# A change to a kernel

A Trainium2 kernel in raw Bass. Each change is traced through the code before it is run; then its result is given, and at the end why.

## The inputs

From the reference program:

~~~python
kernel_name = 'mk_lm_tower_d1_tok_ids2048_r4_e46c6d'
~~~

The reference program's inputs, by name, type and shape:

~~~text
x: int32 [16, 256]
L0_tok_emb_table: float32 [128, 512]
L0_tok_norm_weight: float32 [512]
L0_tok_proj_weight: float32 [512, 512]
L0_attn_Wq: float32 [512, 512]
L0_attn_Wk: float32 [512, 512]
L0_attn_Wv: float32 [512, 512]
L0_attn_Wo: float32 [512, 512]
L0_attn_gamma: float32 [32]
L0_attn_beta: float32 [32]
L0_ffn_SU_ug: float32 [512]
L0_ffn_SU_dp: float32 [2048]
L0_ffn_Wscale_ug: float32 [4096]
L0_ffn_Wscale_dp: float32 [512]
L0_ffn_W_up: float32 [2048, 512]
L0_ffn_W_gate: float32 [2048, 512]
L0_ffn_W_down: float32 [512, 2048]
~~~

## The kernel

This version passes the check below. Parts that the changes do not touch are left out, as marked.

~~~python
from contextlib import ExitStack
import concourse.bass as bass
from concourse import mybir
ALU = mybir.AluOpType
ACT = mybir.ActivationFunctionType
AX = mybir.AxisListType
F32 = mybir.dt.float32
F16 = mybir.dt.float16
I32 = mybir.dt.int32
U32 = mybir.dt.uint32
P = 128
SLOTS = 32
W_TOP = 2.0 ** 12
V_TOP = 2.0 ** 10
A_TOP = 2.0 ** 10
# ... lines 16 to 33 stand in the diff
WO_AT = (18, 20, 22, 24)
X_LOW_AT = (20, 22, 24, 26)
X_MIX_AT = (23, 25, 27, 29)
# ... lines 37 to 49 stand in the diff
    return down_splits(s - 1)[i:i + 1]
def first(n):
    return isinstance(n, int) and n == 0
def tower(nc, x, emb, norm_w, proj_w, wq, wk, wv, wo, gamma, beta, su_ug, su_dp, wsc_ug, wsc_dp,
          w_up, w_gate, w_down, c_square, c_half, c_column, out):
    VOCAB, D = emb.shape
    BATCH, SEQ = x.shape
    DH = gamma.shape[0]
    H = D // DH
    INTER = w_up.shape[0]
    DC = D // P
    FT = INTER // P
    T = 512
    NB = BATCH * SEQ // T
    QUADS = H // 4
    GROUPS = 2 * INTER // 512
    UNITS = GROUPS * DC
# ... lines 67 to 77 left out
    with ctx:
        def sb(name, shape, dt=F32):
            return ctx.enter_context(nc.sbuf_tensor(name, shape, dt))
        def sem(name):
            return ctx.enter_context(nc.semaphore(name))
        h_table = nc.dram_tensor("h_table", [VOCAB, D], F32, kind="Internal").ap()
        wgu = sb("wgu", [P, GROUPS, 4, 2, DC, P], F16)
# ... lines 85 to 87 left out
        wo_t = sb("wo_t", [P, 2, DC, D], F16)
        c16 = sb("c16", [P, 640], F16)
        ident16, cum0, cum1 = c16[:, 0:128], c16[:, 128:384], c16[:, 384:512]
        iota_row = c16[:, 512:640]
        hada16 = sb("hada16", [P, P], F16)
# ... lines 93 to 98 left out
        oT = sb("oT", [P, QUADS, 2, T], F16)
        prod = sb("prod", [P, 2, T])
        x_mid = prod[:, 0, :]
        xn16 = prod[:, 1, :].bitcast(F16)
# ... lines 103 to 111 left out
        x16 = sg[:, :].bitcast(F16).rearrange("p (l d) -> p l d", l=2)
# ... lines 113 to 119 left out
        ve = sb("ve", [P, 4])
        rstd = sb("rstd", [P, 4])
# ... lines 122 to 126 left out
        vn = sb("vn", [P, 16])
# ... lines 128 to 132 left out
        HID = [words(hid[:, i // 2, 8 * (i % 2):8 * (i % 2) + 8, :].rearrange("p a b -> p (a b)")) for i in range(4)]
        GU = [words(wgu[:, n, :, :, :, :].rearrange("p a b c d -> p (a b c d)")) for n in range(GROUPS)]
        WD = [words(wd[:, i, :, :, :, :].rearrange("p q a b c -> p (q a b c)")) for i in range(DC)]
        OT, XT = [words(t[:, :, :, :].rearrange("p a b c -> p (a b c)")) for t in (oT, xT)]
        P16 = words(p16[:, :, :, :].rearrange("p a b c -> p (a b c)"))
        H1A, late = [h1[:, i, :, :].rearrange("p a b -> p (a b)") for i in range(2)]
        small_raw = [v.rearrange("p (a b) -> p a b", a=4) for v in (XT, P16, H1A, HID[2], HID[3])]
# ... lines 140 to 145 left out
        raw = [v.rearrange("p (i d) -> p i d", i=4) for v in GU]
        gb, stat = cnt[:, 0:64], cnt[:, 64:192]
# ... lines 148 to 153 stand in the diff
        eb, eb2, ssd, st4, red, ssw = [late[:, 1920 + 16 * i:1936 + 16 * i] for i in range(6)]
        banks = [ctx.enter_context(nc.psum_tensor(f"bank{i}", [P, 512], F32)) for i in range(8)]
        GATE, UP = banks[0:2], banks[2:4]
        Y = banks[0:4]
        PICK = banks[4:6]
        COUNT = banks[7]
        HEADS = [banks[6 + i][:, 0:8 * (DH + 1)].rearrange("p (i d) -> p i d", d=DH + 1) for i in range(2)]
        WOUT = banks[6:8]
# ... lines 162 to 168 stand in the diff
        ids_land idc_land hrow_land stored
        dve_step pool_step
        emb_ss emb_n t_ready t_copied vt_ready vt_copied proj_ready tok_ready x1_ready qk_ready v_ready
# ... lines 172 to 178 stand in the diff
        heads_ready den_done rden_done o_done oh_done ol_done o_flipped oT_done
        wo_ready h1_done bn_done mv_done ve_done rstd_done xs_done xa_done xm_done xh_done xl_done
        flip_ready xc_done xhada_ready xThi_done xT_done
        gate_ready up_ready silu_done a_done ah_done al_done y_ready y_done y_last_done""".split()
        S = {n: sem(n) for n in names}
        def column(n):
            return 4 * (n // 2) + FT * (n % 2)
        def unit_place(u):
            return 2 * (u // 8) + u % 2, u // 2 % 4
        def unit_raw(x):
            if x < UNITS:
                n, i = unit_place(x)
                return raw[n][:, i, :]
            v = x - UNITS
            return WD[DOWN_ORDER[v // 4]][:, 512 * (v % 4):512 * (v % 4) + 512]
        def unit_scale(x):
            if x < UNITS:
                n, i = unit_place(x)
                return rn[:, column(n) + i:column(n) + i + 1]
            dt = DOWN_ORDER[(x - UNITS) // 4]
            return wsd_s[:, dt:dt + 1]
        def unit_home(x):
            if x < UNITS:
                n, i = unit_place(x)
# ... lines 203 to 210 stand in the diff
            return v[:, :].rearrange("p (w c) -> p w c", w=2)[:, :, 4 * g:4 * g + 4]
# ... lines 212 to 214 left out
        def _(sp):
# ... lines 216 to 245 left out
            def load_ids_rows(n):
                sp.wait_ge(S["c_land"], 16)
                sp.wait_ge(S["onehotT_ready"], n)
                nc.sync.dma_start(ids_b[:, :], x_rows[n:n + 1, :].broadcast_to([P, T])).then_inc(S["ids_land"], 16)
            def load_ids_columns(n):
                sp.wait_ge(S["c_land"], 16)
# ... lines 252 to 265 stand in the diff
                sp.wait_ge(S["ol_done"], QUADS * n + q + 1)
                nc.sync.dma_start_transpose(oT[:, q, :, :].rearrange("p l (m t) -> p (l m) t", t=P),
                                            o16.rearrange("p l d -> p (l d)")).then_inc(S["oT_land"], 16)
            def x_turn(n, m):
                sp.wait_ge(S["xl_done"], 4 * n + m + 1)
                sp.wait_ge(S["xhada_ready"], 4 * n + m)
                nc.sync.dma_start_transpose(xn16.rearrange("p (k t) -> p k t", t=P),
                                            x16.rearrange("p l d -> p (l d)")).then_inc(S["xn_land"], 16)
            def block_io(b):
# ... lines 275 to 279 left out
                for m in range(4):
# ... lines 281 to 285 left out
                    if m < 3:
                        sp.wait_ge(S["y_done"], 3 * b + m + 1)
                    else:
                        sp.wait_ge(S["y_last_done"], b + 1)
                    nc.sync.dma_start(out_rows[b, m, :, :], o_out[m][:, :]).then_inc(S["stored"], 16)
                    if b + 1 < NB and m < 3:
# ... lines 292 to 300 stand in the diff
                if s in SUMS_AT:
                    o_turn(1, SUMS_AT.index(s))
            for b in range(NB):
                block_io(b)
            sp.wait_ge(S["stored"], 16 * 4 * NB)
            sp.wait_ge(S["h_stored"], 16)
        @block.gpsimd
        def _(pool):
# ... lines 309 to 314 left out
            def power(dst, src):
                return nc.gpsimd.tensor_tensor(dst, src, mhalf[:, 0:src.shape[1]], ALU.pow)
            def pair_power(g):
                pool.wait_ge(S["gu_rn"], g + 1)
                nc.gpsimd.tensor_tensor(pair_columns(rn, g), pair_columns(ss, g),
                                        mhalf[:, 0:8].rearrange("p (w c) -> p w c", w=2), ALU.pow).then_inc(S["gu_pow"], 1)
            def bound_power(i):
                pool.wait_ge(S["bound_low"], i + 1)
                power(red[:, 8 + i:9 + i], red[:, 4 + i:5 + i]).then_inc(S["bound_pow"], 1)
# ... lines 324 to 340 left out
            first_rows()
# ... lines 342 to 353 stand in the diff
                    pool.wait_ge(S["ph_done"], H * n + h + 1)
                    pair_of_head = p_pair(n, h)
                    nc.gpsimd.tensor_tensor(pair_of_head[:, 1, h % 4, :], prod[:, h % 2, :], pair_of_head[:, 0, h % 4, :],
# ... lines 357 to 363 stand in the diff
                    nc.gpsimd.tensor_tensor(o16[:, 1, :], wide[:, :], o16[:, 0, :], ALU.subtract)\
                        .then_inc(S["ol_done"], 1)
                if s in ROWS_AT and not first(n):
# ... lines 367 to 373 left out
                if s in wo_at:
                    m = wo_at.index(s)
                    pool.wait_ge(S["ve_done"], 4 * n + m + 1)
                    power(rstd[:, m:m + 1], ve[:, m:m + 1]).then_inc(S["rstd_done"], 1)
            def feed(b, s):
                if s < FT:
# ... lines 380 to 400 stand in the diff
                feed(b, s)
                if s == 0:
# ... lines 403 to 410 stand in the diff
                product(1, s)
# ... lines 412 to 422 left out
        def _(dve):
# ... lines 424 to 435 left out
            def pair_norm(g):
                dve.wait_ge(S["gu_ss"], 8 * g + 8)
                nc.vector.tensor_scalar(pair_columns(ss, g), pair_columns(ss, g), TINY, None, ALU.max).then_inc(S["gu_rn"], 1)
            def pair_scale(g):
                dve.wait_ge(S["gu_pow"], g + 1)
                link(power_of_two(pair_columns(rnp, g), pair_columns(rn, g)))
# ... lines 442 to 451 stand in the diff
                    dve.wait_ge(S["d_ss"], k + 4)
# ... lines 453 to 464 left out
            def bound_low(i):
                dve.wait_ge(S["bound_sum"], i + 1)
                nc.vector.tensor_scalar(red[:, 4 + i:5 + i], SUMS[:, i:i + 1], TINY, None, ALU.max)\
                    .then_inc(S["bound_low"], 1)
# ... lines 469 to 481 left out
            def half_scale(i):
                dve.wait_ge(S["bound_pow"], i + 1)
                c, cu = slice(8 * i, 8 * i + 8), slice(FT + 8 * i, FT + 8 * i + 8)
                link(power_of_two(gl[:, 6 + i:7 + i], red[:, 8 + i:9 + i]))
                link(nc.vector.tensor_scalar(kap[:, c], sc[:, cu], gl[:, 6 + i:7 + i], 2.0 ** 15, ALU.mult, ALU.mult))
                link(nc.vector.tensor_tensor(kap[:, c], kap[:, c], su_d[:, c], ALU.mult))
# ... lines 488 to 518 left out
            nc.vector.tensor_copy(hada16[:, :], hada).then_inc(S["hada16_ready"], 1)
# ... lines 520 to 588 left out
            def wo_terms():
                dve.wait_ge(S["wo_sq"], 4)
                nc.vector.reduce_sum(st4[:, 4:5], st4[:, 0:4], AX.X)
                link(nc.vector.reduce_max(st4[:, 6:7], vn[:, 8:12], AX.X))
                nc.vector.tensor_tensor(st4[:, 5:6], st4[:, 6:7], st4[:, 6:7], ALU.mult).then_inc(S["wo_scale"], 1)
            def wo_total():
                dve.wait_ge(S["wo_sum"], 1)
                link(nc.vector.tensor_scalar(red[:, 0:1], SUMS[:, 0:1], TINY, None, ALU.max))
                nc.vector.tensor_tensor(red[:, 2:3], SUMS[:, 1:2], red[:, 0:1], ALU.mult).then_inc(S["wo_scale"], 1)
            def wo_fit():
                dve.wait_ge(S["wo_scale"], 3)
                link(power_of_two(gl[:, 2:3], red[:, 3:4]))
                link(nc.vector.tensor_scalar(vn[:, 0:4], vn[:, 8:12], gl[:, 2:3], 2.0 ** 15, ALU.mult, ALU.mult))
                link(nc.vector.reciprocal(gl[:, 4:5], gl[:, 2:3]))
# ... lines 603 to 609 stand in the diff
                    i = H * n + s
# ... lines 611 to 617 left out
            def head_rows(n, q):
                i = QUADS * n + q
                dve.wait_ge(S["heads_ready"], i + 1)
                for k in range(2):
                    z = HEADS[k][:, :, DH:DH + 1].rearrange("p (m h) a -> p m (h a)", m=2)
                    last = nc.vector.tensor_tensor(zr[:, 2 * k:2 * k + 2, :], z,
# ... lines 624 to 636 left out
            def x_low(n, m):
                dve.wait_ge(S["xh_done"], 4 * n + m + 1)
                nc.vector.scalar_tensor_tensor(x16[:, 1, :], wide[:, :], rstd[:, m:m + 1], x16[:, 0, :],
                                               ALU.mult, ALU.subtract).then_inc(S["xl_done"], 1)
            def xT_low(n, m):
                dve.wait_ge(S["xThi_done"], 4 * n + m + 1)
                c = slice(m * P, (m + 1) * P)
                nc.vector.tensor_tensor(xT[:, 1, :, c], PICK[1][:, :].rearrange("p (k t) -> p k t", t=P), xT[:, 0, :, c],
                                        ALU.subtract).then_inc(S["xT_done"], 1)
# ... lines 646 to 664 left out
                nc.vector.tensor_scalar(ve[:, m:m + 1], mv[:, 1:2], 1e-5, None, ALU.add).then_inc(S["ve_done"], 1)
# ... lines 666 to 673 left out
            def attend(n, s):
# ... lines 675 to 680 left out
                if s in WO_AT:
                    row_sum(n, WO_AT.index(s))
                    row_norm(n, WO_AT.index(s))
# ... lines 684 to 701 stand in the diff
                    dve.wait_ge(S["silu_done"], i + 1)
# ... lines 703 to 707 left out
            def finish(b, m):
# ... lines 709 to 712 left out
                nc.vector.scalar_tensor_tensor(o_out[m][:, :], Y[m][:, :], k_d,
                                               h1[:, bass.ds(b % 2, 1), m, :].rearrange("p a d -> p (a d)"),
# ... lines 715 to 747 stand in the diff
                else:
# ... lines 749 to 795 left out
        def _(act):
            squares = {}
            def square_sum(dst, src, name, unused=sg[:, :], **kw):
                if squares:
                    act.wait_ge(S[squares["last"]], squares[squares["last"]])
                squares[name] = squares.get(name, 0) + 1
                squares["last"] = name
                out = unused if len(src.shape) == 2 else unused.rearrange("p (k d) -> p k d", d=src.shape[2])
                nc.scalar.activation(out, src, ACT.Square, accum_out=dst, **kw).then_inc(S[name], 1)
            def copy(dst, src, **kw):
                return nc.scalar.activation(dst, src, ACT.Copy, **kw)
            def gu_square(n, i):
                if i == 0:
                    act.wait_ge(S[f"gu_land{n}"], 16)
                if n == 4 and i == 0:
                    act.wait_ge(S["v_ready"], 1)
                square_sum(ss[:, column(n) + i:column(n) + i + 1], raw[n][:, i, :], "gu_ss",
                           unused=sg[:, :] if n < 4 else HID[1][:, 0:512])
            def down_square(j, i):
                dt = DOWN_ORDER[j]
                if i == 0:
# ... lines 817 to 837 stand in the diff
                             (su_b[:, :], rows(su_ug, D))):
# ... lines 839 to 859 left out
            for n in range(2):
                for i in range(4):
                    gu_square(n, i)
            def qk_copy(i):
                act.wait_ge(S["qk_turned"], i + 1)
# ... lines 865 to 873 stand in the diff
            copy(cnt[:, :], COUNT0[:, :]).then_inc(S["count_copied"], 1)
# ... lines 875 to 878 left out
            for j in range(4):
                nc.scalar.activation(sq[:, j, :], SCORE[j][:, :], ACT.Square).then_inc(S["a_sq"], 1)
                act.wait_ge(S["a_sq"], j + 1)
                copy(att_v[:, 0, j, :, :], sq[:, j, :].rearrange("p (q v) -> p q v", v=P), scale=32.0).then_inc(S["a_hi"], 1)
            def val_high():
                act.wait_ge(S["v_ready"], 1)
                copy(val[:, 0, :, 0:DH], QKV[2][:, :].rearrange("p (h d) -> p h d", d=DH), scale=V_TOP).then_inc(S["v_hi"], 1)
            def wo_high(k):
# ... lines 887 to 893 stand in the diff
                    act.wait_ge(S["p_done"], H * n)
                    copy(cnt[:, :], COUNT[:, :]).then_inc(S["count_copied"], 1)
# ... lines 896 to 908 left out
            def xT_high(n, m):
                act.wait_ge(S["xhada_ready"], 4 * n + m + 1)
                if m == 0:
                    act.wait_ge(S["up_ready"], FT * n)
                copy(xT[:, 0, :, m * P:(m + 1) * P], PICK[1][:, :].rearrange("p (k t) -> p k t", t=P))\
                    .then_inc(S["xThi_done"], 1)
            def x_high(n, m):
                act.wait_ge(S["xm_done"], 4 * n + m + 1)
                act.wait_ge(S["rstd_done"], 4 * n + m + 1)
                if first(n):
                    act.wait_ge(S["flip_ready"], m)
                elif not (isinstance(n, int) and m == 0):
                    act.wait_ge(S["xn_land"], 16 * (4 * (n - 1) + m))
                copy(x16[:, 0, :], wide[:, :], scale=rstd[:, m:m + 1]).then_inc(S["xh_done"], 1)
# ... lines 923 to 929 left out
            def attend_first(s):
                if s in O_AT0:
                    head_high(0, O_AT0.index(s))
                if s in O_FLIP_AT0:
                    q = O_FLIP_AT0.index(s)
# ... lines 935 to 948 stand in the diff
                    act.wait_ge(S["bound_done"], 1)
                half = v % 4 // 2
                copy(wd[:, DOWN_ORDER[v // 4], v % 4, 0, :, :].rearrange("p f d -> p (f d)"), D_HADA[v % 2][:, :],
                     scale=s_w[:, half:half + 1]).then_inc(S["d_hi"], 1)
            def feed(b, s, bank, between=()):
                if s < FT:
                    i = FT * b + s
                    act.wait_ge(S["gate_ready"], i + 1)
                    nc.scalar.activation(sg[:, :], bank[:, :], ACT.Silu, scale=sc[:, s:s + 1]).then_inc(S["silu_done"], 1)
            def feed_high(b, s):
# ... lines 959 to 977 stand in the diff
                    act.wait_ge(S["sc_ready"], 2)
                feed(0, s, GATE0[s] if s < FT else None)
                for x in units_beside(s):
# ... lines 981 to 986 left out
                for v in down_splits(s):
                    unit_high(UNITS + v)
                product(1, s)
# ... lines 990 to 998 stand in the diff
                for s in range(SLOTS):
# ... lines 1000 to 1012 left out
        def _(pe):
            mm = nc.tensor.matmul
            def turn(bank, pieces, rights, done):
                for i in range(4):
                    if rights is None:
                        last = nc.tensor.transpose(bank[:, i * P:(i + 1) * P], pieces(i), ident)
                    else:
                        last = mm(bank[:, i * P:(i + 1) * P], pieces(i), rights(i), start=True, stop=True)
                last.then_inc(done, 1)
            def split_mm(dst, w, v, first, final):
# ... lines 1023 to 1028 stand in the diff
            def down_hada(v):
                if v > 1:
                    pe.wait_ge(S["d_lo"], v - 1)
                if v == 0:
                    pe.wait_ge(S["bound_low"], 3)
                pe.wait_ge(*landed(UNITS + v))
                w = wd[:, DOWN_ORDER[v // 4], v % 4, :, :, :].rearrange("p l f d -> p l (f d)")
                mm(D_HADA[v % 2][:, :], hada16[:, :], w[:, 0, :], start=True, stop=False)
                mm(D_HADA[v % 2][:, :], hada16[:, :], w[:, 1, :], start=False, stop=True).then_inc(S["d_hada"], 1)
            pe.wait_ge(S["c_land"], 16)
            def small_unit(u):
                if 4 <= u < 12:
                    pe.wait_ge(S["t_copied"], u - 3)
                if 12 <= u < 16:
# ... lines 1043 to 1052 stand in the diff
                turn(TURN_SMALL[u], lambda i: w[:, i, k * P:(k + 1) * P], r, S["t_ready"])
            pe.wait_ge(S["emb_n"], 1)
            turn(VT, lambda i: embn[:, i * P:(i + 1) * P], None, S["vt_ready"])
# ... lines 1056 to 1113 left out
            def attend(n, s):
# ... lines 1115 to 1118 left out
                for h in (0, 1) if s == 0 else (s + 1,) if s + 1 < H else ():
# ... lines 1120 to 1124 left out
                    if h < 2 and not first(n):
                        pe.wait_ge(S["xT_done"], 4 * n)
                    if not (isinstance(n, int) and i < 2):
# ... lines 1128 to 1134 stand in the diff
                    if first(n):
                        pe.wait_ge(S["oT_done"], q)
                    if not (first(n) and q == 0):
                        pe.wait_ge(S["o_done"], QUADS * n + q)
# ... lines 1139 to 1144 left out
                    for m in range(4):
                        for j in range(4):
                            for w, p in ((0, 0), (1, 0), (0, 1)):
                                begin = m % 2 == 0 and j == 0 and w == 0 and p == 0
                                final = m % 2 == 1 and j == 3 and p == 1
                                last = mm(HEADS[m // 2][:, 4 * (m % 2) + j, :], weights[:, p, j, m * P:(m + 1) * P],
                                          val[:, w, 4 * q + j, :], start=begin, stop=final, skip_group_check=True)
                    last.then_inc(S["heads_ready"], 1)
                if first(n) and s in O_FLIP_AT0:
                    q = O_FLIP_AT0.index(s)
                    pe.wait_ge(S["ol_done"], QUADS * n + q + 1)
                    bank = banks[6][:, :].bitcast(F16)
                    for l in range(2):
                        for m in range(4):
# ... lines 1159 to 1199 stand in the diff
                    last = split_mm(bank[:, :], [wgu[:, n, i, l, k, :] for l in range(2)],
                                    [xT[:, l, k, :] for l in range(2)], k == 0, k == DC - 1)
                last.then_inc(done, 1)
# ... lines 1203 to 1217 left out
            def feed(b, s):
                if s < FT:
# ... lines 1220 to 1226 left out
                    feed_half(s, 0, GATE[s % 2], S["gate_ready"])
# ... lines 1228 to 1243 stand in the diff
                        pe.wait_ge(S["xT_done"], 4)
                        pe.wait_ge(S["wo_lo"], 4)
                    if s >= 2:
                        pe.wait_ge(S["silu_done"], s - 1 if s < 9 else s)
                    pe.wait_ge(*landed(2 * s))
# ... lines 1249 to 1257 left out
                    pe.wait_ge(*landed(2 * s + 1))
                    feed_half(s, 1, UP0, S["up_ready"])
                    for v in down_third(s, 1):
                        down_hada(v)
                else:
                    if s == FT:
                        pe.wait_ge(S["silu_done"], FT)
                    if s < FT + 4:
                        pe.wait_ge(S["d_lo"], 13 + s - FT)
                    feed_down(0, s)
                attend(1, s)
                for v in down_third(s, 2):
# ... lines 1270 to 1286 left out
    ident = np.eye(P, dtype=np.float32)
# ... lines 1288 to 1310 left out
~~~

## The check

Each version is built for the chip and then run in the instruction-level simulator with its race detector on. The run must end, and the outputs must be finite and agree with the reference within bounds. A version can fail by a data race, a semaphore race, a deadlock, NaN or inf, wrong values, a read of memory that it has not written, or a refusal by the build. The simulator fills memory that was never written with NaN and refuses most reads of bytes that still belong to an earlier tile. The race detector takes semaphore waits and drains, with what follows from them, as order. Queue order serves between TensorE's matmuls and transposes, except in the row-tile case below; on another engine it does not order a compute instruction's write after an earlier compute instruction's read, whatever the distance. It also counts as data races, when nothing orders them, two engines on one PSUM bank and 32-partition quadrant, reads included; two matmuls from different row tiles of one tiling mode into one bank and quadrant; and two Pool instructions in which different Q7 cores both read or both write the same 16 partitions, the cores being counted from each operand's start partition. A wait on an engine's compute instruction covers its earlier compute instructions. Most reads of SBUF or PSUM bytes last written under another tensor's name are refused, padding included.

## Change 1, to the kernel above

~~~diff
--- before.py
+++ after.py
@@ -16,18 +16,16 @@
 TINY = 1e-30
 EXPONENT = 0x7F800000
 RING = 3
-UNIT_AT = tuple(range(2, 10)) + tuple(range(16, 24))
-UNITS_BESIDE = 8
-SQUARES_AT = {4 + j: (2 + j // 4, j % 4) for j in range(8)} | {12 + j: (4 + j // 4, j % 4) for j in range(8)} \
-    | {20 + j: (6 + j // 4, j % 4) for j in range(8)}
-NORM_AT = {13: 1, 21: 2, 29: 3}
-SCALE_AT = {15: 1, 23: 2, 31: 3}
-BOUND_AT = 17
+TURNED = 12
+UNIT_AT = tuple(range(1, 13))
+UNITS_BESIDE = 10
+SQUARES_AT = {j: (3, j) for j in range(4)} | {8 + j: (4 + j // 4, j % 4) for j in range(8)}
+WO_SQUARES_AT = (4, 5, 6, 7)
+WO_UNIT_AT = (13, 14, 15, 16)
+DOWN_SQUARES = (3, 3, 3, 3, 2, 2)
 BOUND_BESIDE, FIT_BESIDE = 1, 6
-WO_UNIT_AT = (8, 9, 10, 11)
-WO_FIT_AT = 5
-MIX_BESIDE = (0, 0, 1, 1, 2, 2, 3, 3, 4, 4, 5, 5, 6, 6, 7, 7)
-SPLIT_BESIDE = (9, 9, 9, 10, 10, 10, 11, 11, 11, 12, 12, 12, 13, 13, 13, 14)
+MIX_BESIDE = (2, 2, 3, 3, 4, 4, 5, 5, 6, 6, 7, 7, 8, 8, 9, 9)
+SPLIT_BESIDE = (10, 10, 10, 11, 11, 11, 12, 12, 12, 13, 13, 13, 14, 14, 14, 15)
 DOWN_ORDER = (3, 2, 0, 1)
 SUMS_AT = (4, 8, 12, 15)
 ROWS_AT = (17, 19, 21, 23)
@@ -37,13 +35,14 @@
 HEADS_AT0 = (4, 8, 12, 16)
 O_AT0 = (5, 9, 13, 16)
 O_FLIP_AT0 = (6, 10, 14, 17)
-WO_AT0 = (18, 19, 20, 21)
-X_HIGH_AT0 = (19, 20, 22, 23)
-X_FLIP_AT0 = (21, 22, 23, 24)
+SLOTS0 = 18
 def units_before(s):
     return [UNIT_AT.index(s)] if s in UNIT_AT else []
 def units_beside(s):
-    return [len(UNIT_AT) + 2 * s, len(UNIT_AT) + 2 * s + 1] if s < UNITS_BESIDE else []
+    return [TURNED + 2 * s, TURNED + 2 * s + 1] if s < UNITS_BESIDE else []
+def down_squares(s):
+    first = sum(DOWN_SQUARES[:s])
+    return range(first, first + DOWN_SQUARES[s]) if s < len(DOWN_SQUARES) else ()
 def down_splits(s):
     return [v for v in range(16) if SPLIT_BESIDE[v] == s]
 def down_third(s, i):
@@ -148,6 +147,7 @@
         prm = wide[0:52, 0:128]
         stage = [late[:, 512 * i:512 * i + 512].bitcast(F16).rearrange("p (l d) -> p l d", l=2) for i in range(RING)]
         v_diag = late[:, 1024:1536].rearrange("p (a b) -> p a b", a=4)
+        unit_diag = [late[:, 128 * i:128 * i + 128] for i in range(4)]
         p16_odd = hid[:, 0, 0:8, :].rearrange("p (l j) t -> p l j t", l=2)
         ident, hada = late[:, 1536:1664], late[:, 1664:1792]
         ss, rn, rnp, inv = [late[:, 1792 + 32 * i:1824 + 32 * i] for i in range(4)]
@@ -162,7 +162,8 @@
         GATE0, UP0, D_HADA = [banks[0], banks[1]] * 4 + [banks[0]] * 8, banks[2], [banks[3], banks[1]]
         COUNT0 = banks[2]
         SUMS = banks[3]
-        TURN_SMALL = [banks[4], banks[5], banks[0], banks[1]] * 3 + [banks[0], banks[3]] * 2 + [banks[0], banks[1]] * 2
+        TURN_SMALL = [banks[4], banks[5], banks[0], banks[1]] * 3 + [banks[0], banks[3]] * 2
+        TURN = banks[0:3]
         VT, PROJ, QKV, QK_TURN, SCORE = banks[6], banks[7], [banks[7], banks[6], banks[1]], banks[4:6], banks[4:8]
         names = """c_land e_land nw_land p_land w_land0 w_land1 w_land2 w_land3 par_land h_stored
         gu_land0 gu_land1 gu_land2 gu_land3 gu_land4 gu_land5 gu_land6 gu_land7 d_land0 d_land1 d_land2 d_land3
@@ -172,7 +173,7 @@
         prm_ready prm_copied hada16_ready
         feat_ready score_ready a_sq a_hi a_lo v_hi v_lo wo_hi wo_lo wo_scale wo_sum
         wv_sq wv_ss wv_diag wo_sq pow_asked pow_given qk_turned qk_copied
-        gu_ss gu_rn gu_pow gu_scaled st_scaled st_hi st_lo st_low turn_land0 turn_land1 turn_land2
+        gu_ss gu_rn gu_pow gu_scaled turned st_diag st_scaled st_hi st_lo st_low turn_land0 turn_land1 turn_land2
         d_ss d_mix sc_ready bound_asked bound_sum bound_low bound_pow bound_done
         d_hada d_hi d_lo oT_land xn_land
         onehotT_ready onehot_ready count_ready count_copied picked p_done ph_done pl_done
@@ -203,8 +204,14 @@
                 return wgu[:, n, i, :, :, :].rearrange("p l k f -> p (l k) f")
             v = x - UNITS
             return wd[:, DOWN_ORDER[v // 4], v % 4, :, :, :].rearrange("p l f d -> p (l f) d")
+        def turning(x):
+            return S[f"turn_land{(x - TURNED) % RING}"]
         def landed(x):
-            return S[f"turn_land{x % RING}"], 16 * (x // RING + 1)
+            if x < TURNED:
+                return S["st_lo"], x + 1
+            return turning(x), 16 * ((x - TURNED) // RING + 1)
+        def stage_of(x):
+            return stage[(x - TURNED) % RING]
         def p_pair(n, h):
             return p16_odd if first(n) and h // 4 % 2 else p16
         def pair_columns(v, g):
@@ -252,14 +259,12 @@
                 sp.wait_ge(S["hrow_land"], 64 * n)
                 nc.sync.dma_start(ids_c[:, :], x_cols[n, :, :]).then_inc(S["idc_land"], 16)
             def unit_turn(x):
-                if x < 8:
-                    sp.wait_ge(S["st_lo"], x + 1)
-                elif x < UNITS:
-                    sp.wait_ge(S["st_low"], x - 7)
+                if x < UNITS:
+                    sp.wait_ge(S["st_low"], x - TURNED + 1)
                 else:
-                    sp.wait_ge(S["st_lo"], x - UNITS + 9)
-                nc.sync.dma_start_transpose(unit_home(x), stage[x % RING].rearrange("p l d -> p (l d)"))\
-                    .then_inc(landed(x)[0], 16)
+                    sp.wait_ge(S["st_lo"], x - UNITS + TURNED + 1)
+                nc.sync.dma_start_transpose(unit_home(x), stage_of(x).rearrange("p l d -> p (l d)"))\
+                    .then_inc(turning(x), 16)
             def o_turn(n, q):
                 if q == 0:
                     sp.wait_ge(S["wo_ready"], 4 * n)
@@ -292,9 +297,6 @@
                         x_turn(b + 1, m + 1)
             load_ids_rows(1)
             load_ids_columns(1)
-            for s in range(SLOTS):
-                for x in units_before(s):
-                    unit_turn(x)
             for s in range(SUMS_AT[3] + 1):
                 for x in units_beside(s) + [UNITS + v for v in down_splits(s)]:
                     unit_turn(x)
@@ -342,12 +344,9 @@
             def wo_power():
                 pool.wait_ge(S["wo_scale"], 2)
                 power(red[:, 3:4], red[:, 2:3]).then_inc(S["wo_scale"], 1)
-            def unit_scaled(x):
-                pool.wait_ge(S["gu_scaled"], x // 8 + 1)
-                nc.gpsimd.tensor_scalar(unit_raw(x), unit_raw(x), unit_scale(x), None, ALU.mult).then_inc(S["st_scaled"], 1)
             def unit_low(x):
                 pool.wait_ge(S["st_hi"], x + 1)
-                nc.gpsimd.tensor_tensor(stage[x % RING][:, 1, :], unit_raw(x), stage[x % RING][:, 0, :], ALU.subtract)\
+                nc.gpsimd.tensor_tensor(stage_of(x)[:, 1, :], unit_raw(x), stage_of(x)[:, 0, :], ALU.subtract)\
                     .then_inc(S["st_low"], 1)
             def product(n, h):
                 if h < H:
@@ -357,7 +356,7 @@
                                             ALU.subtract)\
                         .then_inc(S["pl_done"], 1)
             def attend(n, s):
-                sums_at, wo_at = (O_AT0, WO_AT0) if first(n) else (SUMS_AT, WO_AT)
+                sums_at, wo_at = (O_AT0, ()) if first(n) else (SUMS_AT, WO_AT)
                 if s in sums_at:
                     q = sums_at.index(s)
                     pool.wait_ge(S["oh_done"], QUADS * n + q + 1)
@@ -380,21 +379,23 @@
                     pool.wait_ge(S["ah_done"], FT * b + s + 1)
                     nc.gpsimd.tensor_tensor(hid[:, 1, s, :], a32[:, :], hid[:, 0, s, :], ALU.subtract)\
                         .then_inc(S["al_done"], 1)
-            for s in range(SLOTS):
-                for x in units_before(s + 2):
-                    if x >= 8:
-                        unit_scaled(x)
+            def row_power(m):
+                pool.wait_ge(S["ve_done"], m + 1)
+                power(rstd[:, m:m + 1], ve[:, m:m + 1]).then_inc(S["rstd_done"], 1)
+            for s in range(SLOTS0):
                 product(0, s)
                 attend(0, s)
-                if s == WO_FIT_AT - 2:
+                if s == 6:
+                    pair_power(1)
+                if s == 10:
                     wo_power()
-                for x in units_before(s):
-                    if x >= 8:
-                        unit_low(x)
-                if s in NORM_AT:
-                    pair_power(NORM_AT[s])
-                if s == BOUND_AT + 2:
-                    bound_power(0)
+            row_power(0)
+            pair_power(2)
+            row_power(1)
+            bound_power(0)
+            row_power(2)
+            row_power(3)
+            pair_power(3)
             def pair(b, s):
                 if s:
                     product(b + 1, s)
@@ -403,8 +404,6 @@
                     product(b + 1, s)
                 attend(b + 1, s)
             for s in range(SLOTS):
-                for x in units_beside(s):
-                    unit_scaled(x)
                 feed(0, s)
                 for x in units_beside(s):
                     unit_low(x)
@@ -442,10 +441,22 @@
                 nc.vector.reciprocal(pair_columns(inv, g), pair_columns(rnp, g))
                 nc.vector.tensor_scalar(pair_columns(rn, g), pair_columns(rnp, g), W_TOP, None, ALU.mult)\
                     .then_inc(S["gu_scaled"], 1)
+            def unit_diagonal(x):
+                n, i = unit_place(x)
+                if x >= 4:
+                    dve.wait_ge(S["turned"], x - 3)
+                dve.wait_ge(S["gu_scaled"], x // 8 + 1)
+                nc.vector.tensor_scalar(unit_diag[x % 4], ident, unit_scale(x), None, ALU.mult).then_inc(S["st_diag"], 1)
             def unit_low(x):
                 dve.wait_ge(S["st_hi"], x + 1)
-                nc.vector.scalar_tensor_tensor(stage[x % RING][:, 1, :], unit_raw(x), unit_scale(x), stage[x % RING][:, 0, :],
-                                               ALU.mult, ALU.subtract).then_inc(S["st_lo"], 1)
+                if x < TURNED:
+                    n, i = unit_place(x)
+                    nc.vector.tensor_tensor(wgu[:, n, i, 1, :, :].rearrange("p k f -> p (k f)"), TURN[x % 3][:, :],
+                                            wgu[:, n, i, 0, :, :].rearrange("p k f -> p (k f)"), ALU.subtract)\
+                        .then_inc(S["st_lo"], 1)
+                else:
+                    nc.vector.scalar_tensor_tensor(stage_of(x)[:, 1, :], unit_raw(x), unit_scale(x), stage_of(x)[:, 0, :],
+                                                   ALU.mult, ALU.subtract).then_inc(S["st_lo"], 1)
             def down_mix(k):
                 dt = DOWN_ORDER[k // 4]
                 if k % 4 == 0:
@@ -603,7 +614,7 @@
                 nc.vector.tensor_scalar(k_o, gl[:, 4:5], 2.0 ** -15 / V_TOP, None, ALU.mult).then_inc(S["wo_scale"], 1)
             def wo_low(k):
                 dve.wait_ge(S["wo_hi"], k + 1)
-                nc.vector.scalar_tensor_tensor(wo_t[:, 1, k, :], TURN_SMALL[16 + k][:, :], vn[:, k:k + 1], wo_t[:, 0, k, :],
+                nc.vector.scalar_tensor_tensor(wo_t[:, 1, k, :], TURN[(TURNED + k) % 3][:, :], vn[:, k:k + 1], wo_t[:, 0, k, :],
                                                ALU.mult, ALU.subtract).then_inc(S["wo_lo"], 1)
             def product(n, s):
                 if s < H:
@@ -684,18 +695,28 @@
             def attend_first(s):
                 if s in O_AT0:
                     head_rows(0, O_AT0.index(s))
-                if s in WO_AT0:
-                    m = WO_AT0.index(s)
+            def tail():
+                for m in range(4):
                     row_sum(0, m)
                     if m:
                         x_low(0, m - 1)
                     if m > 1:
                         xT_low(0, m - 2)
                     row_norm(0, m)
-                if s == WO_AT0[3] + 1:
-                    xT_low(0, 2)
-                    x_low(0, 3)
-                    xT_low(0, 3)
+                    if m == 0:
+                        pair_norm(2)
+                        half_terms(0)
+                    if m == 1:
+                        pair_scale(2)
+                        bound_low(0)
+                    if m == 2:
+                        half_scale(0)
+                    if m == 3:
+                        pair_norm(3)
+                xT_low(0, 2)
+                x_low(0, 3)
+                xT_low(0, 3)
+                pair_scale(3)
             def feed(b, s, bank):
                 if s < FT:
                     i = FT * b + s
@@ -715,33 +736,30 @@
                                                ALU.mult, ALU.add).then_inc(S["y_done" if m < 3 else "y_last_done"], 1)
             att_low(0)
             att_low(1)
-            for s in range(SLOTS):
+            for s in range(SLOTS0):
                 product(0, s)
                 if s < 2:
                     att_low(2 + s)
-                if s == 1:
-                    wo_terms()
                 if s == 2:
                     val_low()
-                    wo_total()
-                for x in units_before(s):
-                    if x < 8:
-                        unit_low(x)
-                if s == WO_FIT_AT:
-                    wo_fit()
+                for x in units_before(s - 1):
+                    unit_low(x)
                 if s - 1 in WO_UNIT_AT:
                     wo_low(WO_UNIT_AT.index(s - 1))
+                for x in units_before(s + 1):
+                    unit_diagonal(x)
                 attend_first(s)
-                if s in NORM_AT:
-                    pair_norm(NORM_AT[s])
-                if s in SCALE_AT:
-                    pair_scale(SCALE_AT[s])
-                if s == BOUND_AT:
-                    half_terms(0)
-                if s == BOUND_AT + 2:
-                    bound_low(0)
-                if s == BOUND_AT + 4:
-                    half_scale(0)
+                if s == 5:
+                    pair_norm(1)
+                if s == 7:
+                    pair_scale(1)
+                if s == 8:
+                    wo_terms()
+                if s == 9:
+                    wo_total()
+                if s == 11:
+                    wo_fit()
+            tail()
             for s in range(SLOTS):
                 if s == 0:
                     ids(1)
@@ -817,21 +835,24 @@
                     act.wait_ge(S[f"d_land{dt}"], 16)
                 square_sum(ssd[:, 4 * dt + i:4 * dt + i + 1], WD[dt][:, 512 * i:512 * i + 512], "d_ss", unused=HID[1][:, 0:512])
             def unit_high(x):
-                if x < 8:
-                    act.wait_ge(S["gu_scaled"], 1)
-                elif x < UNITS:
-                    act.wait_ge(S["st_scaled"], x - 7)
+                if x < TURNED:
+                    n, i = unit_place(x)
+                    act.wait_ge(S["turned"], x + 1)
+                    copy(wgu[:, n, i, 0, :, :].rearrange("p k f -> p (k f)"), TURN[x % 3][:, :]).then_inc(S["st_hi"], 1)
+                    return
+                if x >= TURNED + RING:
+                    act.wait_ge(*landed(x - RING))
+                else:
+                    act.wait_ge(S["wo_ready"], 1)
+                if x < UNITS:
+                    act.wait_ge(S["gu_scaled"], x // 8 + 1)
+                    copy(unit_raw(x), unit_raw(x), scale=unit_scale(x)).then_inc(S["st_scaled"], 1)
+                    act.wait_ge(S["st_scaled"], x - TURNED + 1)
+                    copy(stage_of(x)[:, 0, :], unit_raw(x)).then_inc(S["st_hi"], 1)
                 else:
                     act.wait_ge(S["d_mix"], 4 * ((x - UNITS) // 4) + 4)
                     act.wait_ge(S["bound_done"], 1)
-                if x == 2:
-                    act.wait_ge(S["t_ready"], 16)
-                if x >= RING:
-                    act.wait_ge(*landed(x - RING))
-                if 8 <= x < UNITS:
-                    copy(stage[x % RING][:, 0, :], unit_raw(x)).then_inc(S["st_hi"], 1)
-                else:
-                    copy(stage[x % RING][:, 0, :], unit_raw(x), scale=unit_scale(x)).then_inc(S["st_hi"], 1)
+                    copy(stage_of(x)[:, 0, :], unit_raw(x), scale=unit_scale(x)).then_inc(S["st_hi"], 1)
             for dst, src in ((c16[:, :], c_half), (ccol[:, :], c_column), (gb[:, 0:DH], rows(gamma, DH)),
                              (gb[:, DH:2 * DH], rows(beta, DH)), (prm[0:16, :], in_rows(su_dp)),
                              (prm[16:48, :], in_rows(wsc_ug)), (prm[48:52, :], in_rows(wsc_dp)),
@@ -865,9 +886,8 @@
                 copy(qkT[:, 512 * i:512 * i + 512], QK_TURN[i][:, :]).then_inc(S["qk_copied"], 1)
             for u in range(12, 16):
                 small_copy(u)
-            act.wait_ge(S["w_land3"], 16)
-            for rt in range(DC):
-                square_sum(st4[:, rt:rt + 1], small_raw[4][:, rt, :], "wo_sq")
+            for i in range(4):
+                gu_square(2, i)
             qk_copy(0)
             act.wait_ge(S["feat_ready"], 2)
             act.wait_ge(S["count_ready"], 1)
@@ -887,7 +907,7 @@
                 if k == 0:
                     act.wait_ge(S["wo_scale"], 4)
                 act.wait_ge(S["t_ready"], 17 + k)
-                copy(wo_t[:, 0, k, :], TURN_SMALL[16 + k][:, :], scale=vn[:, k:k + 1]).then_inc(S["wo_hi"], 1)
+                copy(wo_t[:, 0, k, :], TURN[(TURNED + k) % 3][:, :], scale=vn[:, k:k + 1]).then_inc(S["wo_hi"], 1)
             def product(n, s):
                 if s == 0 and not first(n):
                     act.wait_ge(S["count_ready"], n + 1)
@@ -935,14 +955,21 @@
                     act.wait_ge(S["o_flipped"], q + 1)
                     copy(oT[:, q, :, :], banks[6][:, :].bitcast(F16).rearrange("p (l t) -> p l t", l=2))\
                         .then_inc(S["oT_done"], 1)
-                if s in X_HIGH_AT0:
-                    x_high(0, X_HIGH_AT0.index(s))
-                if s in X_FLIP_AT0:
-                    m = X_FLIP_AT0.index(s)
-                    act.wait_ge(S["flip_ready"], m + 1)
-                    act.wait_ge(S["xhada_ready"], m)
-                    copy(xn16, PICK[0][:, :].bitcast(F16)).then_inc(S["xc_done"], 1)
-                    xT_high(0, m)
+            def x_copied(m):
+                act.wait_ge(S["flip_ready"], m + 1)
+                act.wait_ge(S["xhada_ready"], m)
+                copy(xn16, PICK[0][:, :].bitcast(F16)).then_inc(S["xc_done"], 1)
+            def tail():
+                for m in range(4):
+                    if m:
+                        x_copied(m - 1)
+                    x_high(0, m)
+                    if m:
+                        xT_high(0, m - 1)
+                    gu_square(6 + m // 2, 2 * (m % 2))
+                    gu_square(6 + m // 2, 2 * (m % 2) + 1)
+                x_copied(3)
+                xT_high(0, 3)
             def down_unit(v):
                 act.wait_ge(S["d_hada"], v + 1)
                 if v == 0:
@@ -959,19 +986,22 @@
                 if s < FT:
                     act.wait_ge(S["a_done"], FT * b + s + 1)
                     copy(hid[:, 0, s, :], a32[:, :]).then_inc(S["ah_done"], 1)
-            for s in range(SLOTS):
+            for s in range(SLOTS0):
                 product(0, s)
                 if s == 1:
                     val_high()
                 for x in units_before(s):
                     unit_high(x)
-                if s - 1 in WO_UNIT_AT:
-                    wo_high(WO_UNIT_AT.index(s - 1))
+                if s in WO_UNIT_AT:
+                    wo_high(WO_UNIT_AT.index(s))
                 attend_first(s)
                 if s in SQUARES_AT:
                     gu_square(*SQUARES_AT[s])
-                if s >= 28:
-                    down_square((s - 28) // 4, s % 4)
+                if s in WO_SQUARES_AT:
+                    act.wait_ge(S["w_land3"], 16)
+                    rt = WO_SQUARES_AT.index(s)
+                    square_sum(st4[:, rt:rt + 1], small_raw[4][:, rt, :], "wo_sq")
+            tail()
             act.wait_ge(S["sc_ready"], 1)
             for s in range(SLOTS):
                 if s == 8:
@@ -990,9 +1020,8 @@
                 attend(1, s)
                 for v in down_third(s, 2):
                     down_unit(v)
-                if s < 6:
-                    down_square(1 + s // 2, 2 * (s % 2))
-                    down_square(1 + s // 2, 2 * (s % 2) + 1)
+                for i in down_squares(s):
+                    down_square(i // 4, i % 4)
             act.wait_ge(S["y_ready"], 4)
             act.wait_ge(S["stored"], 64)
             with act.Fori(1, NB - 1) as b:
@@ -1023,6 +1052,21 @@
                 mm(dst, w[0], v[0], start=first, stop=False)
                 mm(dst, w[0], v[1], start=False, stop=False)
                 return mm(dst, w[1], v[0], start=False, stop=final)
+            def ring_wait(y):
+                if y == 1:
+                    pe.wait_ge(S["v_lo"], 2)
+                if 3 <= y < TURNED + 3:
+                    pe.wait_ge(S["st_lo"], y - 2)
+                if y >= TURNED + 3:
+                    pe.wait_ge(S["wo_lo"], y - TURNED - 2)
+            def unit_turn(x):
+                n, i = unit_place(x)
+                ring_wait(x)
+                pe.wait_ge(S["st_diag"], x + 1)
+                turn(TURN[x % 3], lambda k: raw[n][:, i, k * P:(k + 1) * P], lambda k: unit_diag[x % 4], S["turned"])
+            def wo_turn(k):
+                ring_wait(TURNED + k)
+                turn(TURN[(TURNED + k) % 3], lambda i: small_raw[4][:, i, k * P:(k + 1) * P], None, S["t_ready"])
             def bound_sum(i):
                 pe.wait_ge(S["bound_asked"], i + 1)
                 mm(SUMS[:, i:i + 1], ones, st4[:, 8 + i:9 + i], start=True, stop=True).then_inc(S["bound_sum"], 1)
@@ -1043,10 +1087,6 @@
                     pe.wait_ge(S["t_copied"], max(12, u - 1))
                 if u == 13:
                     pe.wait_ge(S["prm_copied"], 1)
-                if u == 17:
-                    pe.wait_ge(S["v_lo"], 2)
-                if u >= 18:
-                    pe.wait_ge(S["wo_lo"], u - 17)
                 w = small_raw[u // 4]
                 k = u % 4
                 r = (lambda i: v_diag[:, i, :]) if u // 4 == 3 else None
@@ -1128,7 +1168,7 @@
                         pe.wait_ge(S["p_done"], i - 1)
                     mm(PICK[h % 2][:, :], att[:, 0, h, :], onehotT[:, :], start=True, stop=False)
                     mm(PICK[h % 2][:, :], att[:, 1, h, :], onehotT[:, :], start=False, stop=True).then_inc(S["picked"], 1)
-                heads_at, wo_at, mix_at = (HEADS_AT0, WO_AT0, X_FLIP_AT0) if first(n) else (SUMS_AT, WO_AT, X_MIX_AT)
+                heads_at, wo_at, mix_at = (HEADS_AT0, (), ()) if first(n) else (SUMS_AT, WO_AT, X_MIX_AT)
                 if s in heads_at:
                     q = heads_at.index(s)
                     pe.wait_ge(S["pl_done"], H * n + 4 * q + 4)
@@ -1159,41 +1199,53 @@
                             c = (4 * l + m) * P
                             last = nc.tensor.transpose(bank[:, c:c + P], o16[:, l, m * P:(m + 1) * P], ident16)
                     last.then_inc(S["o_flipped"], 1)
-                if first(n) and s in X_FLIP_AT0:
-                    m = X_FLIP_AT0.index(s)
-                    pe.wait_ge(S["xl_done"], 4 * n + m + 1)
-                    pe.wait_ge(S["xc_done"], 4 * n + m)
-                    bank = PICK[0][:, :].bitcast(F16)
-                    for i in range(2):
-                        for k in range(DC):
-                            c = (DC * i + k) * P
-                            last = nc.tensor.transpose(bank[:, c:c + P], x16[:, i, k * P:(k + 1) * P], ident16)
-                    last.then_inc(S["flip_ready"], 1)
                 if s in mix_at:
-                    m = mix_at.index(s)
-                    if first(n):
-                        pe.wait_ge(S["xc_done"], m + 1)
-                    else:
-                        pe.wait_ge(S["xn_land"], 16 * (4 * (n - 1) + m + 1))
-                    pe.wait_ge(S["xT_done"], 4 * n + m)
-                    if first(n) and m == 0:
-                        pe.wait_ge(S["hada16_ready"], 1)
-                    mm(PICK[1][:, :], hada16[:, :], xn16[:, 0:512], start=True, stop=False)
-                    mm(PICK[1][:, :], hada16[:, :], xn16[:, 512:1024], start=False, stop=True).then_inc(S["xhada_ready"], 1)
+                    x_mix(n, mix_at.index(s))
                 if s in wo_at:
-                    m = wo_at.index(s)
-                    if m == 0 and first(n):
-                        pe.wait_ge(S["oT_done"], QUADS)
-                        pe.wait_ge(S["wo_lo"], 4)
-                    elif m == 0:
-                        pe.wait_ge(S["oT_land"], 16 * QUADS * n)
-                    if m >= 2:
-                        pe.wait_ge(S["h1_done"], 4 * n + m - 1)
-                    c = slice(m * P, m * P + P)
+                    wo_rows(n, wo_at.index(s))
+            def x_flip(m):
+                pe.wait_ge(S["xl_done"], m + 1)
+                pe.wait_ge(S["xc_done"], m)
+                bank = PICK[0][:, :].bitcast(F16)
+                for i in range(2):
                     for k in range(DC):
-                        last = split_mm(WOUT[m % 2][:, :], [oT[:, k, i, c] for i in range(2)],
-                                        [wo_t[:, i, k, :] for i in range(2)], k == 0, k == DC - 1)
-                    last.then_inc(S["wo_ready"], 1)
+                        c = (DC * i + k) * P
+                        last = nc.tensor.transpose(bank[:, c:c + P], x16[:, i, k * P:(k + 1) * P], ident16)
+                last.then_inc(S["flip_ready"], 1)
+            def x_mix(n, m):
+                if first(n):
+                    pe.wait_ge(S["xc_done"], m + 1)
+                else:
+                    pe.wait_ge(S["xn_land"], 16 * (4 * (n - 1) + m + 1))
+                pe.wait_ge(S["xT_done"], 4 * n + m)
+                if first(n) and m == 0:
+                    pe.wait_ge(S["hada16_ready"], 1)
+                mm(PICK[1][:, :], hada16[:, :], xn16[:, 0:512], start=True, stop=False)
+                mm(PICK[1][:, :], hada16[:, :], xn16[:, 512:1024], start=False, stop=True).then_inc(S["xhada_ready"], 1)
+            def wo_rows(n, m):
+                if m == 0 and first(n):
+                    pe.wait_ge(S["oT_done"], QUADS)
+                    pe.wait_ge(S["wo_lo"], 4)
+                elif m == 0:
+                    pe.wait_ge(S["oT_land"], 16 * QUADS * n)
+                if m >= 2:
+                    pe.wait_ge(S["h1_done"], 4 * n + m - 1)
+                c = slice(m * P, m * P + P)
+                for k in range(DC):
+                    last = split_mm(WOUT[m % 2][:, :], [oT[:, k, i, c] for i in range(2)],
+                                    [wo_t[:, i, k, :] for i in range(2)], k == 0, k == DC - 1)
+                last.then_inc(S["wo_ready"], 1)
+            def tail():
+                wo_rows(0, 0)
+                wo_rows(0, 1)
+                wo_rows(0, 2)
+                x_flip(0)
+                wo_rows(0, 3)
+                bound_sum(0)
+                for m in range(4):
+                    x_mix(0, m)
+                    if m < 3:
+                        x_flip(m + 1)
             def feed_half(s, half, bank, done):
                 n, i = 2 * (s // 4) + half, s % 4
                 for k in range(DC):
@@ -1228,16 +1280,17 @@
                     feed_half(s, 1, UP[s % 2], S["up_ready"])
                 else:
                     feed_down(b, s)
-            for s in range(SLOTS):
+            for s in range(SLOTS0):
                 attend(0, s)
                 if s == 0:
                     value()
-                if s == 1:
+                if s == 9:
                     wo_sum()
+                for x in units_before(s):
+                    unit_turn(x)
                 if s in WO_UNIT_AT:
-                    small_unit(16 + WO_UNIT_AT.index(s))
-                if s == BOUND_AT + 1:
-                    bound_sum(0)
+                    wo_turn(WO_UNIT_AT.index(s))
+            tail()
             for s in range(SLOTS):
                 if s < FT:
                     if s == 0:
~~~

### Trace

1. Hunks in order.
 - Constants: `TURNED = 12`, `UNIT_AT` 1..12, `UNITS_BESIDE` 10, new square/wo slots, `SPLIT_BESIDE` one slot later (10..15), `SLOTS0 = 18`, `down_squares`.
 - `unit_diag`: four 128-column blocks in `late[:, 0:512]`.
 - `TURN = banks[0:3]`; `TURN_SMALL` cut to 16; semaphores `turned`, `st_diag`.
 - `landed`, `turning`, `stage_of` renumber the ring.
 - SP: `unit_turn` only for x >= 12.
 - Pool: scaling removed, prologue loop of 18 slots, a tail of powers.
 - DVE: `unit_diagonal`, `unit_low` from PSUM, `wo_low` from `TURN`, `tail`.
 - ACT: `unit_high` from PSUM or in-place scaling, squares moved, `tail`, `down_squares`.
 - PE: `ring_wait`, `unit_turn`, `wo_turn`, `x_flip`, `x_mix`, `wo_rows`, `tail`.

2. Sizes. `gu_land0..7` gives GROUPS = 8, so INTER = 2048 and FT = 16. The old schedule covers 16 + 16 units, so UNITS = 32 and DC = 4. New: 12 turned, then 12+2s for s in 0..9 gives 12..31. All 32 units are covered.

3. Turned ring. DVE makes diagonal x at slot x, PE turns at slot x+1, ACT copies at x+1, DVE subtracts at x+2. Unit 0: `st_diag` 1, `turned` 1, `st_hi` 1, `st_lo` 1. Unit 4: the diagonal reuses `unit_diag[0]` after `turned` >= 1; PE writes bank 1 after `st_lo` >= 2, which is unit 1 finished. Unit 11: bank 2 after `st_lo` >= 9, which is unit 8. DVE reads a bank only after `st_hi`, so ACT and DVE never meet there. No cycle.

4. Does unit 1 or 2 overwrite a live bank? Bank 1 is `QKV[2]`: `pe.wait_ge(S["v_lo"], 2)` covers both reads. Bank 2 is `COUNT0`: ACT copied it before `v_high`, and DVE waited for that before `v_lo`, so the same wait covers it. Bank 0 last held small unit 14, copied by ACT ahead of the `a_hi` increments that DVE waits on before `st_diag`. Closed.

5. Layout. `raw[n][:, i, :]` is 2048 bytes per partition, exactly the span of `wgu[:, n, i, :, :, :]`. PE reads it, and ACT overwrites only after `turned` x+1. The matmul output is raw transposed and scaled by the column's power of two, in (k f) order, the same order as `unit_home`. fp32 operands match on both sides, and each piece fills 128 of 512 bank columns. Closed.

6. `wo_turn`: y = 12..15 at slots 13..16. y = 15 waits `wo_lo` >= 1, which DVE gives at slot 14. `wo_low(3)` is at DVE slot 17, still below 18. `wo_scale` runs 1 (slot 8), 2 (slot 9), 3 (PE 9/Pool 10 chain), and `wo_fit` at slot 11 precedes `wo_high` at 13. The first main feed waits `wo_lo` >= 4 before touching banks 0 and 2. Closed.

7. Tails. DVE m=1: `x_low(0,0)` needs `xh_done` 1, from ACT `x_high(0)` after Pool `row_power(0)`. `pair_scale(2)` needs `gu_pow` 3, from Pool after `gu_rn` 3. `bound_low(0)` needs `bound_sum` 1; PE issues it after `wo_rows(0,3)`, needing `h1_done` 2, and `x_flip(0)`, needing `xl_done` 1, both from DVE rows 0 and 1 already passed. DVE m=3: `pair_norm(3)` needs `gu_ss` 32; ACT's last square follows `x_high(3)` (`rstd_done` 4, from row 3 already normed) and `xT_high(0,2)` (`xhada_ready` 3). PE `x_mix(0,2)` needs `xT_done` 2, given by `xT_low(0,1)` at m=3. The tail does not lock. Tail squares of groups 6 and 7 write to `HID[1]`, not to `sg` where `x16` lives.

8. Stage ring. x=12 uses `stage[0]`, which holds diagonals; ACT itself waited on `turned` 12 earlier, and Pool follows through `st_hi`. `st_low` counts 1..20 for x = 12..31; `st_lo` counts 1..12, then x-UNITS+13 for the down units. For x = 47 (v = 15) SP waits `st_lo` 28, the correct number. ACT's in-place scaling is separated from its next read by `st_scaled`. Closed.

9. Down splits. `down_third(s, i)` returns `down_splits(s - 1)[i:i + 1]`. Old: v=15 had slot 14, so `down_third(15, 0) = [15]`. New: 10 has v 0..2, 11 has 3..5, 12 has 6..8, 13 has 9..11, 14 has 12..14, 15 has v = 15 alone. So `down_third(15, 0..2)` is 12, 13, 14, and v = 15 appears only as `down_third(16, 0)`. Does PE ask for that one at slot 16?

10. PE's main loop begins `for s in range(SLOTS): if s < FT:`. The printed `down_third(s, 1)` stands inside that branch, beside `feed_half(s, 1, UP0, ...)`. Lines 1249 to 1257, between the two `landed` waits of the same branch, are omitted; they sit between lines of that indentation, so an index-0 call there runs only for s < 16. The printed `else` branch has only the `silu_done` wait, the `d_lo` wait and `feed_down(0, s)`. After it come `attend(1, s)` and `for v in down_third(s, 2)`. At s = 16 `down_third(16, 2)` is the slice [2:3] of a one-item list, hence empty. `down_hada(15)` is therefore never issued by any printed path, and v=15 belongs to no earlier slot.

11. Consequence. `d_lo` rises once per v: `down_hada` waits `d_lo >= v - 1` with two `D_HADA` banks, which is the two-back rule. PE at s = 16 waits 13 + 0 = 13 (v 0..12, satisfied), s = 17 waits 14, s = 18 waits 15 (v = 14, hada at the end of slot 15, satisfied). At s = 19 `pe.wait_ge(S["d_lo"], 13 + s - FT)` asks for 16. That needs `down_unit(15)` on ACT, which begins `act.wait_ge(S["d_hada"], v + 1)`, i.e. 16, while PE has incremented `d_hada` only 15 times. If ACT reaches `down_unit(15)` at its slot 16 it stops there already; if it has no such call, `d_lo` still ends at 15. Neither placement of ACT's hidden lines frees PE.

12. Could the last unit be issued after the slot loop? Lines 1270 on are omitted, but PE cannot get past the wait at s = 19 to reach them, and the unchanged old schedule had v=15 served at slot 15.

13. Weighing. The prologue's riskiest new accesses, the `TURN` banks and `unit_diag`, are ordered by `v_lo`, `st_lo` and `turned`; no race was found there. The missing `down_hada(15)` is certain on every schedule and leaves PE waiting for a `d_lo` value that cannot come. The forecast is a deadlock in the first block's second half.

Verdict before the run: it deadlocks (chance of passing: 4 in 100).

### Result

The version deadlocked.

~~~text
DeadlockException: Deadlock detected!
simulate(): machine quiescent with 8 timeline(s) still parked — deadlock:
  The program has branches, so an instruction said to be still to come may never run.
  Core 0: ACT is stuck at I-2907 (Activation, kernel.py:824): d_hada (Sem182) is 15 and must be >= 16. Everything found on this core that adds to it has run; PE I-4666 (Matmult, kernel.py:1081) is the last in program order.
  Core 0: PE is stuck at I-4726 (EventSemaphore, just before kernel.py:1052): d_lo (Sem184) is 15 and must be >= 16. DVE I-1647 (TensorScalarPtr, kernel.py:474) would add 1, but DVE is stuck at it.
  Core 0: SP is stuck at I-164 (EventSemaphore, just before kernel.py:277): xl_done (Sem213) is 4 and must be >= 5. DVE I-1671 (TensorScalarPtr, kernel.py:650) would add 1, but comes 15 instructions after I-1647, where DVE is stuck; 7 more instructions would add to it.
  Core 0: PL is stuck at I-649 (TensorTensor, kernel.py:318): ve_done (Sem207) is 4 and must be >= 5. DVE I-1658 (TensorScalarPtr, kernel.py:676) would add 1, but comes 7 instructions after I-1647, where DVE is stuck; 7 more instructions would add to it.
  Core 0: DVE is stuck at I-1647 (TensorScalarPtr, kernel.py:474): d_hi (Sem183) is 15 and must be >= 16. ACT I-2907 (Activation, kernel.py:824) would add 1, but ACT is stuck at it.
~~~

## Trying a fix

Step 10 of the trace found it: `down_hada(15)` is never issued. The message agrees: `d_hada` stays 15, ACT's `down_unit(15)` needs 16, DVE waits for `d_hi` 16 and PE for `d_lo` 16. The last `SPLIT_BESIDE` entry, 15, needs PE's index-0 call at slot 16.

~~~diff
--- before.py
+++ after.py
@@ -1314,4 +1314,6 @@
                         down_hada(v)
                 else:
+                    for v in down_third(s, 0):
+                        down_hada(v)
                     if s == FT:
                         pe.wait_ge(S["silu_done"], FT)
~~~

PE issues unit 15 once, at slot 16; later slices are empty. It waits `d_lo` 14, which covers unit 13 in the same bank 1, and its transpose needs nothing from slot 16. By the `d_lo` waits, `Y[1]` likely begins at slot 20, after `d_lo` 16. ACT and DVE already hold their calls. The remaining risk is a second fault in the new prologue or behind slot 19 that the deadlock hid. Chance of passing: 80 in 100.

The patched version passed the check.

The run confirms that the index-0 call at slot 16 ends the deadlock, with no second fault in the check; the patched version was not run on a chip. It cures the fault by issuing the missing product, adds no wait beyond `down_hada`'s own, and keeps the whole change. A table ending at slot 14 is another place to mend, untested. That `Y[1]` begins at slot 20 is a guess at left-out lines.

## Why change 1 failed

The rule comes from the code: PE must issue each `down_hada(v)` once, or the waits on its product cannot be met. Before the change the table ended in 14, so the last unit fell in `down_third(15, 0)`, inside PE's `if s < FT:` branch, and that slot protected it. On a chip the same wait could never be met: the Trainium skill's hang page lists unsatisfiable semaphore waits as a cause of hangs (not run).

The trace in hindsight. The forecast was right, by the true cause. Steps 9 to 11 decided it, and their numbers hold when recounted.

The failing run bears out step 10's reliance on the omitted lines between the two `landed` waits, and settles step 11's open point about ACT: it does reach the call for unit 15 and stops there. Step 4 also rested on left-out lines, for what `val_low` and the `count_copied` chain wait on. The patched version leaves that part unchanged and passed.

To carry over. When a schedule table shifts work to a later slot, list for each engine's loop which slot serves the last item, and check that the branch taken in that slot still makes the call, most of all where a helper looks one slot back.
